# A change to a kernel

A Trainium2 kernel in raw Bass for eight cores. Each change is traced through the code before it is run; then its result is given, and at the end why.

## The inputs

From the reference program:

~~~python
kernel_name = 'mk_sandwich_d1_jaxref_1024_8fa582'
~~~

The reference program's inputs, by name, type and shape, before any split over the cores:

~~~text
L0_attn_x: float32 [8, 4096, 1024]
L0_ffn_slot_init: float32 [64, 1024]
L0_ffn_w1: float32 [2048, 512]
L0_ffn_b1: float32 [512]
L0_ffn_w2: float32 [512, 64]
L0_ffn_b2: float32 [64]
L0_ffn_tau: float32 [1]
L0_ffn_Wih: float32 [3072, 1024]
L0_ffn_Whh: float32 [3072, 1024]
L0_ffn_bih: float32 [3072]
L0_ffn_bhh: float32 [3072]
L0_ffn_wq: float32 [1024, 256]
L0_ffn_bq: float32 [256]
L0_ffn_wk: float32 [1024, 256]
L0_ffn_bk: float32 [256]
L0_ffn_wv: float32 [1024, 1024]
L0_ffn_bv: float32 [1024]
L0_ffn_ln_g: float32 [1024]
L0_ffn_ln_b: float32 [1024]
L0_ffn_wvp: float32 [1024, 1024]
L0_ffn_bvp: float32 [1024]
L0_ffn_wo: float32 [1024, 1024]
L0_ffn_bo: float32 [1024]
~~~

## The kernel

This version passes the check below.

~~~python
import numpy as np
import ml_dtypes
import concourse.bass as bass
import concourse.mybir as mybir
from concourse.bass_utils import run_bass_kernel_spmd
from contextlib import ExitStack
F32 = mybir.dt.float32
BF16 = mybir.dt.bfloat16
AF = mybir.ActivationFunctionType
OP = mybir.AluOpType
AX = mybir.AxisListType.X
P = 128
NT = 32
NP = NT // 2
D = 1024
H = 512
NS = 64
DQ = 256
EPS = 1e-5
NCORES = 8
NX1 = 5
NX3 = 8
GC = 4
NW = 2
NMID = 4
NSL = NW + NMID
NCHUNK = 52
NG = NCHUNK // GC
ROWS = ("bhr", "bhz", "bhn", "bir", "biz", "bin", "bv", "bvp", "g", "b", "bo")
NROW = 2 * len(ROWS)
SELECT = {"r": ("bhr", "bir"), "z": ("bhz", "biz"), "hn": ("bhn",), "in": ("bin",), "bv": ("bv",),
          "bvp": ("bvp",), "g": ("g",), "b": ("b",), "bo0": 0, "bo1": 1}
NSEL = len(SELECT)
BY_TILE = ("stats", "make_x1", "cumsum", "sq_c", "scale2", "make_x2", "sq_x", "make_x3", "trans",
           "evac_t", "slot_in")
ORDER = [
    ("hidden_b", -2), ("top", -3), ("sq_x", -1), ("stats", 6), ("sq_c", 1), ("shift", -3),
    ("make_x2", 0), ("trans", -2), ("hidden_a", -2), ("exps", -3), ("weigh", -3), ("scale2", 1),
    ("sq_x", 0), ("cumsum", 2), ("make_x3", -1), ("slot_in", -8), ("slot_in", -7), ("make_x1", 3),
    ("make_x2", 1), ("gelu_b", -2), ("evac_t", -2), ("make_x3", 0), ("gelu_a", -2), ("stats", 7),
    ("sq_c", 2), ("scale2", 2), ("trans", -1), ("logits", -2), ("cumsum", 3), ("evac_t", -1),
    ("make_x1", 4),
]
class Lane:
    def __init__(self, sem):
        self.sem = sem
        self.count = 0
        self.ops = []
        self.reached = {}
    def _need(self, need):
        out = []
        for tok in need:
            if tok is None:
                continue
            sem, val = tok
            if self.reached.get(id(sem), 0) < val:
                self.reached[id(sem)] = val
                out.append(tok)
        return out
    def put(self, fn, *need):
        w = self._need(need)
        self.count += 1
        self.ops.append((w, fn, self.sem, 1))
        return (self.sem, self.count)
    def quiet(self, fn, *need):
        self.ops.append((self._need(need), fn, None, 0))
    def dma(self, sem, fn, *need):
        self.ops.append((self._need(need), fn, sem, 16))
        return (sem, 16)
    def wait(self, *need):
        self.ops.append((self._need(need), None, None, 0))
    def play(self, eng):
        for waits, fn, sem, inc in self.ops:
            for s, v in waits:
                eng.wait_ge(s, v)
            if fn is None:
                continue
            ins = fn(eng)
            if sem is not None:
                ins.then_inc(sem, inc)
def _build():
    nc = bass.Bass("TRN2", target_bir_lowering=False)
    def din(name, shp, dt=F32):
        return nc.dram_tensor(name, shp, dt, kind="ExternalInput").ap()
    x_d = din("x", [NT * P, D])
    out_d = nc.dram_tensor("out", [NT * P, D], F32, kind="ExternalOutput").ap()
    w1a_d = din("w1a", [P, 8 * H])
    w1b_d = din("w1b", [P, 8 * H])
    w2_d = din("w2", [P, 4 * NS])
    b1_d = din("b1", [H])
    b2_d = din("b2", [NS])
    tau_d = din("tau", [1])
    st_d = din("slotT", [P, 8 * NS])
    spk_d = din("slotP", [P, H])
    whh_d = din("whh", [3, P, 8 * D])
    wmid_d = din("wmid", [NG, P, GC * D])
    rows_d = din("rows", [NROW, H])
    bqk_d = din("bqk", [P, 4])
    wbf_d = nc.dram_tensor("wbf", [NG, P, GC * D], BF16, kind="Internal").ap()
    cmat_d = din("c_mat", [P, 4 * P], BF16)
    ce2_d = din("c_e2", [P, NT])
    cps_d = din("c_ps", [P, P])
    csel_d = din("c_sel", [NS, NSEL * P], BF16)
    x_r = x_d.rearrange("(j p) c -> p j c", p=P)
    out_r = out_d.rearrange("(j p) c -> p j c", p=P)
    def row(ap, n, parts):
        return ap.rearrange("(o j) -> o j", o=1).broadcast_to((parts, n))
    es = ExitStack()
    with es:
        sbt = lambda name, shp, dt=F32: es.enter_context(nc.sbuf_tensor(name, shp, dt))
        nsem = [0]
        def sem(name):
            nsem[0] += 1
            return es.enter_context(nc.semaphore(f"{name}_{nsem[0]}"))
        PE, DV, AC, PO = (Lane(sem(n)) for n in ("pe", "dv", "ac", "po"))
        SP = Lane(None)
        sb_x = sbt("sb_x", [P, NT * D])
        cmat = sbt("cmat", [P, 4 * P], BF16)
        c_e2 = sbt("ce2", [P, NT])
        alpha = sbt("alpha", [P, NT * NS], BF16)
        gh = sbt("gh", [P, 3 * H])
        sT = sbt("sT", [P, 8 * NS], BF16)
        w2 = sbt("w2_s", [P, 4 * NS], BF16)
        b2b = sbt("b2b", [P, NS])
        mv = sbt("mv", [P, NT * 2])
        nm = sbt("nm", [P, NT])
        r1 = sbt("r1", [P, NT])
        sq = sbt("sqs", [P, NT])
        s2 = sq
        vr = sbt("vr", [P, NT])
        r3 = vr
        half = sbt("half", [P, 4])
        tmp = sbt("tmp", [P, 8])
        smT = sbt("smT", [P, 8], BF16)
        smf = sbt("smf", [P, 8])
        crow = sbt("crow", [P, H], BF16)
        brow = sbt("brow", [NS, H], BF16)
        csel = sbt("csel", [NS, NSEL * P], BF16)
        tau = sbt("tau_s", [P, 1])
        itau = sbt("itau", [P, 1])
        bn6 = sbt("bn6", [P, 24])
        wsl = sbt("wsl", [P, NW * GC * D], BF16)
        tri, upr, one, eye = (cmat[:, k * P:(k + 1) * P] for k in range(4))
        R0 = es.enter_context(nc.psum_tensor("R0", [P, D], F32))
        R1 = es.enter_context(nc.psum_tensor("R1", [P, D], F32))
        R2 = es.enter_context(nc.psum_tensor("R2", [P, D], F32))
        R3 = es.enter_context(nc.psum_tensor("R3", [P, D], F32))
        RR = [R0, R1, R2, R3]
        SI = R2[:, 0:H]
        XB = R2[:, H:D].bitcast(BF16)
        BA = R3[:, 0:H]
        BB = R3[:, H:D]
        ea = ExitStack()
        sba = lambda name, shp, dt=F32: ea.enter_context(nc.sbuf_tensor(name, shp, dt))
        x1b = sba("x1b", [P, NX1 * D], BF16)
        w1a = sba("w1a_s", [P, 8 * H], BF16)
        junk = sba("junk", [P, D], BF16)
        xT = sba("xT", [P, 8 * 2 * P], BF16)
        htb = sba("htb", [P, 4 * 2 * P], BF16)
        x3b = sba("x3b_s", [P, NX3 * D], BF16)
        Lb = sba("Lb", [P, 2 * 4 * NS])
        db = sba("db", [P, 4 * NS])
        eb = db
        m8 = sba("m8", [P, 2 * 32])
        zb = sba("zb", [P, 4])
        rz = sba("rz", [P, 4])
        w1b = x3b[:, 4 * D:4 * D + 8 * H]
        rowf = x3b[0:NS, 3 * D:4 * D].bitcast(F32)
        b1r = Lb[0:NS, 0:H]
        xtail = sb_x[:, 24 * D:32 * D].bitcast(BF16)
        whh_at = (xtail[:, 0:8 * D], xtail[:, 8 * D:16 * D], wsl[:])
        def xs(j):
            return sb_x[:, j * D:(j + 1) * D]
        def x1s(j):
            return x1b[:, (j % NX1) * D:(j % NX1 + 1) * D]
        def x3s(j):
            return x3b[:, (j % NX3) * D:(j % NX3 + 1) * D]
        xTv = xT[:].rearrange("p (c t k) -> p c t k", t=2, k=P)
        kc = SP.dma(sem("c"), lambda s: s.dma_start(out=cmat[:], in_=cmat_d))
        xin = {}
        def load_x(a, n, *need):
            k = SP.dma(sem("x"), lambda s: s.dma_start(
                out=sb_x[:, a * D:(a + n) * D].rearrange("p (j c) -> p j c", c=D),
                in_=x_r[:, a:a + n, :]), *need)
            for j in range(a, a + n):
                xin[j] = k
        def gdma(name, out, in_, *need):
            return PO.dma(sem(name), lambda g: g.dma_start(out=out, in_=in_), *need)
        kst = gdma("st", sT[:], st_d)
        krz0 = PO.put(lambda g: g.memset(rowf, 0.0))
        khalf = PO.put(lambda g: g.memset(half[:], -0.5))
        kcz = PO.put(lambda g: g.memset(crow[:], 0.0))
        kbz = PO.put(lambda g: g.memset(brow[:], 0.0))
        load_x(0, 2)
        ke2 = SP.dma(sem("e2"), lambda s: s.dma_start(out=c_e2[:], in_=ce2_d))
        ktau = SP.dma(sem("tau"), lambda s: s.dma_start(out=tau[:], in_=row(tau_d, 1, P)))
        kb1 = SP.dma(sem("b1"), lambda s: s.dma_start(out=b1r, in_=row(b1_d, H, NS)))
        kb2 = SP.dma(sem("b2"), lambda s: s.dma_start(out=b2b[:], in_=row(b2_d, NS, P)))
        load_x(2, 2)
        krow = [SP.dma(sem("rows"), lambda s, o=o: s.dma_start(out=rowf[o:o + NROW, :], in_=rows_d), krz0)
                for o in (0, 32)]
        ksel = SP.dma(sem("sel"), lambda s: s.dma_start(out=csel[:], in_=csel_d))
        for a in range(4, 24, 2):
            load_x(a, 2)
        kw1a = gdma("w1a", w1a[:], w1a_d, xin[0])
        kw1b = gdma("w1b", w1b, w1b_d)
        kw2 = gdma("w2", w2[:], w2_d)
        kwh = {}
        t = DV.put(lambda v: v.tensor_reduce(smf[:], sT[:].rearrange("p (c s) -> p c s", s=NS),
                                             axis=AX, op=OP.add), kst)
        ksm = DV.put(lambda v: v.tensor_scalar(smT[:], smf[:], 1.0 / NS, None, op0=OP.mult), t)
        kst1, kr1, kx1, kC, kq, ks2, kx2, kv, kr3, kx3 = ({} for _ in range(10))
        kT, kxT, khA, khB, kgA, kgB, kL, kLe, kmx, kd, ke, kal, ksi, kag = ({} for _ in range(14))
        tt = {}
        def stats(j):
            b = bn6[:, (j % 2) * 12:(j % 2) * 12 + 12]
            DV.put(lambda v: v.bn_stats(b[:, 0:6], sb_x[:, j * D:j * D + H]), xin[j])
            t = DV.put(lambda v: v.bn_stats(b[:, 6:12], sb_x[:, j * D + H:(j + 1) * D]))
            kag[j] = DV.put(lambda v: v.bn_aggr(mv[:, 2 * j:2 * j + 2], b), t)
            n = 2 if j in (1, 3) else 4 if j > 3 and j % 4 == 3 else 0
            if not n:
                return
            a = j - n + 1
            mvp = mv[:, 2 * a:2 * j + 2].rearrange("p (t k) -> p t k", k=2)
            kn = DV.put(lambda v: v.tensor_scalar(nm[:, a:j + 1], mvp[:, :, 0], -1.0, None, op0=OP.mult), kag[j])
            t = PO.put(lambda g: g.tensor_scalar(r1[:, a:j + 1], mvp[:, :, 1], EPS, 1.0,
                                                 op0=OP.add, op1=OP.mult), kag[j])
            kr = PO.put(lambda g: g.tensor_tensor(r1[:, a:j + 1], r1[:, a:j + 1], half[:, 0:n],
                                                  op=OP.pow), t, khalf)
            for q in range(a, j + 1):
                kst1[q], kr1[q] = kn, kr
        def make_x1(j):
            kx1[j] = PO.put(lambda g: g.tensor_scalar(x1s(j), xs(j), nm[:, j:j + 1], r1[:, j:j + 1],
                                                      op0=OP.add, op1=OP.mult),
                            kr1[j], kst1[j], kC.get(j - NX1 + 2))
        def cumsum(j):
            R = RR[j % 2]
            first = j < 2
            if j >= 2:
                for h in range(2):
                    PE.quiet(lambda e, h=h: e.matmul(R[:, h * H:(h + 1) * H], upr, x1s(j - 2)[:, h * H:(h + 1) * H],
                                                     start=False, stop=False, skip_group_check=True),
                             kx1[j - 2], kx2[j - 2], kq[j - 2])
            if j >= 1:
                for h in range(2):
                    PE.quiet(lambda e, h=h: e.matmul(R[:, h * H:(h + 1) * H], one, x1s(j - 1)[:, h * H:(h + 1) * H],
                                                     start=(j == 1), stop=False, skip_group_check=True),
                             kx1[j - 1], kc)
            PE.quiet(lambda e: e.matmul(R[:, 0:H], tri, x1s(j)[:, 0:H], start=(j == 0), stop=True,
                                        skip_group_check=True), kx1[j], kc)
            kC[j] = PE.put(lambda e: e.matmul(R[:, H:D], tri, x1s(j)[:, H:D], start=(j == 0), stop=True,
                                              skip_group_check=True))
        def sq_c(j):
            kq[j] = AC.put(lambda a: a.activation(junk[:], RR[j % 2][:], AF.Square, scale=1.0 / 32.0,
                                                  accum_out=sq[:, j:j + 1]), kC[j], tt.get("junk"))
            tt["junk"] = kq[j]
        def scale2(j):
            t = PO.put(lambda g: g.tensor_tensor(s2[:, j:j + 1], sq[:, j:j + 1], c_e2[:, j:j + 1], op=OP.add),
                       kq[j], ke2)
            ks2[j] = PO.put(lambda g: g.tensor_tensor(s2[:, j:j + 1], s2[:, j:j + 1], half[:, 0:1], op=OP.pow), t)
        def make_x2(j):
            kx2[j] = DV.put(lambda v: v.scalar_tensor_tensor(xs(j), RR[j % 2][:], s2[:, j:j + 1], xs(j),
                                                             op0=OP.mult, op1=OP.add), ks2[j], kx1[j])
        def sq_x(j):
            kv[j] = AC.put(lambda a: a.activation(junk[:], xs(j), AF.Square, bias=nm[:, j:j + 1],
                                                  accum_out=vr[:, j:j + 1]), kx2[j], tt.get("junk"))
            tt["junk"] = kv[j]
        def make_x3(j):
            t = PO.put(lambda g: g.tensor_scalar(r3[:, j:j + 1], vr[:, j:j + 1], 1.0 / D, EPS,
                                                 op0=OP.mult, op1=OP.add), kv[j])
            t = PO.put(lambda g: g.tensor_tensor(r3[:, j:j + 1], r3[:, j:j + 1], half[:, 0:1], op=OP.pow), t)
            kx3[j] = PO.put(lambda g: g.tensor_scalar(x3s(j), xs(j), nm[:, j:j + 1], r3[:, j:j + 1],
                                                      op0=OP.add, op1=OP.mult),
                            t, kx2[j], ksi.get(j - NX3), kT.get(j - NX3), kc0 if 4 <= j < NX3 else None,
                            *(kbr if j == 3 else ()))
        def trans(j):
            for dc in range(8):
                fn = lambda e, dc=dc: e.transpose(XB[:, dc * P:(dc + 1) * P],
                                                  x3s(j)[:, dc * P:(dc + 1) * P], eye)
                if dc < 7:
                    PE.quiet(fn, kx3[j], kxT.get(j - 1))
                else:
                    kT[j] = PE.put(fn)
        def evac_t(j):
            kxT[j] = DV.put(lambda v: v.tensor_copy(xTv[:, :, j % 2, :],
                                                    XB.rearrange("p (c k) -> p c k", k=P)),
                            kT[j], khA.get(j // 2 - 1), khB.get(j // 2 - 1))
        def hidden(i, bank, jcs, out, *need):
            for q, jc in enumerate(jcs):
                ob = bank[:, q * 2 * P:(q + 1) * 2 * P]
                for dc in range(8):
                    PE.quiet(lambda e, jc=jc, dc=dc, ob=ob, q=q: e.matmul(
                        ob, w1a[:, dc * H + jc * P:dc * H + (jc + 1) * P],
                        xT[:, dc * 2 * P:(dc + 1) * 2 * P], start=(q == 0 and dc == 0), stop=False,
                        skip_group_check=True), kxT[2 * i], kxT[2 * i + 1], kw1a, *need)
                out[i] = PE.put(lambda e, jc=jc, ob=ob: e.matmul(
                    ob, crow[:, jc * P:(jc + 1) * P], one.unsqueeze(1).broadcast_to((P, 2, P)),
                    start=False, stop=True, skip_group_check=True), *kcr)
        def hidden_a(i):
            hidden(i, BA, (0, 1), khA, kLe.get(i - 1))
        def hidden_b(i):
            hidden(i, BB, (2, 3), khB, kgB.get(i - 1), tt.get("ghB"))
        def gelu_a(i):
            kgA[i] = AC.put(lambda a: a.activation(htb[:, 0:H], BA, AF.Gelu), khA[i], kL.get(i - 1))
        def gelu_b(i):
            kgB[i] = AC.put(lambda a: a.activation(htb[:, H:D], BB, AF.Gelu), khB[i], kL.get(i - 1))
        def logits(i):
            for t2 in range(2):
                for jc in range(4):
                    fn = lambda e, t2=t2, jc=jc: e.matmul(
                        BA[:, t2 * NS:(t2 + 1) * NS], htb[:, jc * 2 * P + t2 * P:jc * 2 * P + (t2 + 1) * P],
                        w2[:, jc * NS:(jc + 1) * NS], start=(t2 == 0 and jc == 0), stop=(jc == 3),
                        skip_group_check=True)
                    if t2 == 1 and jc == 3:
                        kL[i] = PE.put(fn)
                    else:
                        PE.quiet(fn, kgA[i], kgB[i], kw2)
        def Lg(k):
            return Lb[:, (k % 2) * 4 * NS:(k % 2 + 1) * 4 * NS]
        def m8g(k, r):
            v = m8[:, (k % 2) * 32:(k % 2 + 1) * 32].rearrange("p (t k) -> p t k", k=8)
            return v[:, :, r:r + 1].broadcast_to((P, 4, NS))
        def by4(ap):
            return ap.rearrange("p (t s) -> p t s", s=NS)
        def top(i):
            k, o = i // 2, (i % 2) * 2 * NS
            lo = Lg(k)[:, o:o + 2 * NS]
            kLe[i] = DV.put(lambda v: v.tensor_tensor(
                lo.rearrange("p (t s) -> p t s", s=NS), BA[:, 0:2 * NS].rearrange("p (t s) -> p t s", s=NS),
                b2b[:].unsqueeze(1).broadcast_to((P, 2, NS)), op=OP.add), kL[i], kb2, kal.get(4 * k - 5))
            for t2 in range(2):
                q = (k % 2) * 32 + (i % 2) * 16 + 8 * t2
                kmx[i] = DV.put(lambda v, t2=t2, q=q: v.max(out=m8[:, q:q + 8], in_=lo[:, t2 * NS:(t2 + 1) * NS]),
                                kLe[i])
        def shift(i):
            if i % 2:
                k = i // 2
                kd[k] = DV.put(lambda v: v.tensor_tensor(by4(db[:]), by4(Lg(k)), m8g(k, 0), op=OP.subtract),
                               kmx[i], ke.get(k - 1))
        def exps(i):
            if i % 2:
                k = i // 2
                AC.quiet(lambda a: a.preload_act_table(AF.Exp))
                ke[k] = AC.put(lambda a: a.activation(eb[:], db[:], AF.Exp, scale=itau[:]), kd[k], kit,
                               kal.get(4 * k - 1))
                if k < NT // 4 - 1:
                    AC.quiet(lambda a: a.preload_act_table(AF.Gelu))
        def weigh(i):
            if i % 2:
                k = i // 2
                m = DV.put(lambda v: v.tensor_tensor(by4(Lg(k)), by4(Lg(k)), m8g(k, 7), op=OP.is_ge), kd[k])
                t = DV.put(lambda v: v.tensor_tensor(eb[:], eb[:], Lg(k), op=OP.mult), ke[k], m)
                t = DV.put(lambda v: v.tensor_reduce(zb[:], by4(eb[:]), axis=AX, op=OP.add), t)
                t = DV.put(lambda v: v.reciprocal(rz[:], zb[:]), t)
                t = DV.put(lambda v: v.tensor_tensor(
                    by4(alpha[:, 4 * k * NS:4 * (k + 1) * NS]), by4(eb[:]),
                    rz[:].unsqueeze(2).broadcast_to((P, 4, NS)), op=OP.mult), t)
                for q in range(4 * k, 4 * k + 4):
                    kal[q] = t
        def slot_in(j):
            for dc in range(8):
                fn = lambda e, dc=dc: e.matmul(SI[:, dc * NS:(dc + 1) * NS], x3s(j)[:, dc * P:(dc + 1) * P],
                                               alpha[:, j * NS:(j + 1) * NS], start=(j == 0 and dc == 0),
                                               stop=(j == NT - 1), skip_group_check=True)
                if dc < 7:
                    PE.quiet(fn, kal[j], kx3[j])
                else:
                    ksi[j] = PE.put(fn)
        kgh = {}
        def add_rows(out, what, first=True, *need):
            k = list(SELECT).index(what)
            return PE.put(lambda e: e.matmul(out, csel[:, k * P:(k + 1) * P], brow[:], start=first, stop=False,
                                             skip_group_check=True), ksel, *kbr, *need)
        def gate_h(g, bank, *need):
            add_rows(bank, ("r", "z", "hn")[g], True, *need)
            for dc in range(8):
                for h in range(2):
                    fn = lambda e, dc=dc, h=h: e.matmul(
                        bank[h * NS:(h + 1) * NS, :], sT[:, dc * NS:(dc + 1) * NS],
                        whh_at[g][:, dc * D + h * H:dc * D + (h + 1) * H], start=False, stop=(dc == 7),
                        skip_group_check=True)
                    if dc == 7 and h == 1:
                        t = PE.put(fn)
                    else:
                        PE.quiet(fn, kwh[g], kst, *need)
            kgh[g] = AC.put(lambda a: a.activation(gh[:, g * H:(g + 1) * H], bank, AF.Identity), t)
            return t
        def const_sum():
            for dc in range(8):
                fn = lambda e, dc=dc: e.matmul(
                    SI[0:NS, :], smT[:, dc:dc + 1].broadcast_to((P, NS)), w1b[:, dc * H:(dc + 1) * H],
                    start=(dc == 0), stop=(dc == 7))
                if dc < 7:
                    PE.quiet(fn, kw1b, ksm)
            return PE.put(fn)
        def const_row():
            t = DV.put(lambda v: v.tensor_tensor(b1r, SI[0:NS, :], b1r, op=OP.add), kc0, kb1)
            a = DV.put(lambda v: v.tensor_copy(crow[0:1, :], b1r[0:1, :]), t, kcz)
            h = DV.put(lambda v: v.tensor_copy(htb[32:33, 0:H], b1r[32:33, :]), t)
            b = DV.put(lambda v: v.tensor_tensor(crow[32:33, :], b1r[32:33, :], htb[32:33, 0:H], op=OP.subtract),
                       h, kcz)
            return a, b
        def bias_rows():
            a = DV.put(lambda v: v.tensor_copy(brow[0:32, :], rowf[0:32, :]), kbz, *krow)
            h = DV.put(lambda v: v.tensor_copy(htb[32:64, H:D], rowf[32:64, :]), *krow)
            b = DV.put(lambda v: v.tensor_tensor(brow[32:64, :], rowf[32:64, :], htb[32:64, H:D], op=OP.subtract),
                       h, kbz)
            return a, b
        def tau_row():
            t = DV.put(lambda v: v.tensor_reduce(tmp[:, 0:1], tau[:], axis=AX, op=OP.max,
                                                 apply_absolute_value=True), ktau)
            t = DV.put(lambda v: v.tensor_scalar(tmp[:, 1:2], tmp[:, 0:1], 0.1, None, op0=OP.add), t)
            return DV.put(lambda v: v.reciprocal(itau[:], tmp[:, 1:2]), t)
        AC.quiet(lambda a: a.preload_act_table(AF.Gelu))
        STAGE = dict(stats=stats, make_x1=make_x1, cumsum=cumsum, sq_c=sq_c, scale2=scale2, make_x2=make_x2,
                     sq_x=sq_x, make_x3=make_x3, trans=trans, evac_t=evac_t, slot_in=slot_in, hidden_a=hidden_a,
                     hidden_b=hidden_b, gelu_a=gelu_a, gelu_b=gelu_b, logits=logits, top=top, shift=shift,
                     exps=exps, weigh=weigh)
        WHH_AT = {1: 0, 3: 1, 5: 2}
        GATE_AT = {5: 0, 8: 1, 11: 2}
        CAST_AT = {8: (2,), 9: (3,), 10: (4,), 11: (5,), 12: (7, 9), 13: (11,), 14: (6,)}
        def slot(g):
            w = g % NSL
            return (wsl[:, w * GC * D:(w + 1) * GC * D] if w < NW else
                    msl[:, (w - NW) * GC * D:(w - NW + 1) * GC * D])
        DN = R1[:, 0:NS]
        def weight_sum(tiles):
            for j in tiles:
                t = PE.put(lambda e, j=j: e.matmul(DN, one, alpha[:, j * NS:(j + 1) * NS], start=(j == 0),
                                                   stop=(j == NT - 1), skip_group_check=True), kal[j], kx2[NT - 1])
            return t
        tw = {}
        kcast = {}
        for i in range(-4, NP + 6):
            if i in GATE_AT:
                g = GATE_AT[i]
                t = gate_h(g, BB, kgB[i - 3])
                tt["ghB"] = kgh[g]
                if g < 2:
                    load_x(24 + 4 * g, 2, t)
                    load_x(26 + 4 * g, 2, t)
                else:
                    tt["slots"] = t
            if i == 1:
                kbr = bias_rows()
                kit = tau_row()
            if i == 2:
                kc0 = const_sum()
                kcr = const_row()
            if i in WHH_AT:
                g = WHH_AT[i]
                kwh[g] = gdma("whh", whh_at[g], whh_d[g], *((kc0,) if g == 2 else ()))
            if i in CAST_AT:
                for g in CAST_AT[i]:
                    kcast[g] = gdma("cast", wbf_d[g], wmid_d[g])
            if i == 12:
                for g in range(NW):
                    tw[g] = gdma("wm", slot(g), wmid_d[g], tt["slots"])
            if i == NP + 2:
                weight_sum(range(0, NT - 4))
            if i == NP + 3:
                kdn = weight_sum(range(NT - 4, NT))
            for name, off in ORDER:
                n = 2 * i + off if name in BY_TILE else i + off
                if 0 <= n < (NT if name in BY_TILE else NP):
                    STAGE[name](n)
        ea.close()
        em = ExitStack()
        sbm = lambda name, shp, dt=F32: em.enter_context(nc.sbuf_tensor(name, shp, dt))
        msl = sbm("msl", [P, NMID * GC * D], BF16)
        spk = sbm("spk", [P, H])
        c_ps = sbm("cps", [P, P])
        aT = sbm("aT", [P, NP * P], BF16)
        siT = sbm("siT", [P, H], BF16)
        svd = sbm("svd", [P, D], BF16)
        snb = svd[:, 0:H]
        snT = svd[:, H:D]
        vb = siT
        svT = sbm("svT", [P, 8 * 2 * NS], BF16)
        svf = wsl[:, 4 * D:6 * D].bitcast(F32)
        dnr = sbm("dnr", [P, NS])
        qd = sbm("qd", [P, 2 * P], BF16)
        kTs = sbm("kTs", [P, 2 * NS], BF16)
        bqk = sbm("bqk_s", [P, 4])
        ebd = sbm("ebd", [P, P], BF16)
        ebT = sbm("ebT", [P, P], BF16)
        sm = sbm("smx", [P, 16])
        st3 = sbm("st3", [P, 4])
        last_c = kC[NT - 1]
        last_h = khA[NP - 1]
        last_l = kL[NP - 1]
        last_si = ksi[NT - 1]
        last_al = kal[NT - 1]
        last_sqx = kv[NT - 1]
        after_ab = (last_h, last_l, last_si, last_al, last_c, last_sqx)
        kuse = {}
        def wch(c):
            return slot(c // GC)[:, (c % GC) * D:(c % GC + 1) * D]
        def fetch(g):
            free = ((kuse[GC * (g - NSL) + GC - 1],) if g >= NSL else (last_c,) if g == NW else
                    (last_c, last_h) if g == NW + 1 else (last_h, last_l, last_sqx) if g == NW + 2 else after_ab)
            if g in kcast:
                tw[g] = SP.dma(sem("w"), lambda e: e.dma_start(out=slot(g), in_=wbf_d[g]), kcast[g], *free)
            else:
                tw[g] = gdma("w", slot(g), wmid_d[g], *free)
        for g in range(NW, NSL):
            fetch(g)
        stream = iter(range(NSL, NG))
        def feed(n):
            for _ in range(n):
                g = next(stream, None)
                if g is not None:
                    fetch(g)
        kspk = SP.dma(sem("spk"), lambda e: e.dma_start(out=spk[:], in_=spk_d), *after_ab)
        kps = SP.dma(sem("ps"), lambda e: e.dma_start(out=c_ps[:], in_=cps_d), *after_ab)
        kbqk = SP.dma(sem("bqk"), lambda e: e.dma_start(out=bqk[:], in_=bqk_d), *after_ab)
        t = DV.put(lambda v: v.tensor_scalar(dnr[:], DN, 1e-8, None, op0=OP.add), kdn, *after_ab)
        t = DV.put(lambda v: v.reciprocal(dnr[:], dnr[:]), t)
        ksiT = DV.put(lambda v: v.tensor_tensor(
            siT[:].rearrange("p (c s) -> p c s", s=NS), SI.rearrange("p (c s) -> p c s", s=NS),
            dnr[:].unsqueeze(1).broadcast_to((P, 8, NS)), op=OP.mult), t, last_si)
        AC.quiet(lambda a: a.preload_act_table(AF.Exp), last_al)
        kebd = DV.put(lambda v: v.memset(ebd[:], 0.0))
        def proj(bank, lhs, c0, klhs, rows, *need):
            if rows:
                add_rows(bank, rows, True, *need)
            for dc in range(8):
                for h in range(2):
                    fn = lambda e, dc=dc, h=h: e.matmul(
                        bank[h * NS:(h + 1) * NS, :], lhs[:, dc * NS:(dc + 1) * NS],
                        wch(c0 + dc)[:, h * H:(h + 1) * H], start=(dc == 0 and not rows), stop=(dc == 7),
                        skip_group_check=True)
                    if h == 1:
                        kuse[c0 + dc] = PE.put(fn)
                    else:
                        PE.quiet(fn, tw[(c0 + dc) // GC], klhs, *need)
            return kuse[c0 + 7]
        G_R, G_Z, G_N = BA, BB, R0[:, 0:H]
        kr = proj(G_R, siT, 0, ksiT, None, kLe[NP - 1])
        feed(2)
        pr = gh[:, 0:H]
        pz = gh[:, H:D]
        hn = gh[:, D:D + H]
        t = DV.put(lambda v: v.tensor_tensor(pr, G_R, pr, op=OP.add), kr, kgh[0])
        t = AC.put(lambda a: a.activation(pr, pr, AF.Tanh, scale=0.5), t)
        khn = DV.put(lambda v: v.scalar_tensor_tensor(hn, pr, 1.0, hn, op0=OP.add, op1=OP.mult), t, kgh[2])
        kz = proj(G_Z, siT, 8, ksiT, None, kgB[NP - 1])
        feed(2)
        t = DV.put(lambda v: v.tensor_tensor(pz, G_Z, pz, op=OP.add), kz, kgh[1])
        kzt = AC.put(lambda a: a.activation(pz, pz, AF.Tanh, scale=0.5), t)
        kzs = DV.put(lambda v: v.scalar_tensor_tensor(spk[:], pz, 1.0, spk[:], op0=OP.add, op1=OP.mult), kzt, kspk)
        komz = DV.put(lambda v: v.tensor_scalar(pz, pz, -0.5, 0.5, op0=OP.mult, op1=OP.add), kzs)
        kaT = {}
        def alpha_t(q):
            PT = R0[:, H:D].bitcast(BF16)
            for k in range(4):
                fn = lambda e, k=k: e.transpose(PT[:, k * P:(k + 1) * P],
                                                alpha[:, (4 * q + k) * P:(4 * q + k + 1) * P], eye)
                if k < 3:
                    PE.quiet(fn, kal[8 * q + 7], kx2[NT - 2], kaT.get(q - 1))
                else:
                    t = PE.put(fn)
            kaT[q] = AC.put(lambda a: a.activation(aT[:, 4 * q * P:4 * (q + 1) * P], PT[:, 0:4 * P], AF.Identity),
                            t, *after_ab)
        for q in range(4):
            alpha_t(q)
        kn = proj(G_N, siT, 16, ksiT, "in", kx2[NT - 2])
        feed(2)
        t = DV.put(lambda v: v.scalar_tensor_tensor(hn, hn, 0.5, G_N, op0=OP.mult, op1=OP.add), kn, khn)
        kgn = t
        t = AC.put(lambda a: a.activation(hn, hn, AF.Tanh), t)
        t = DV.put(lambda v: v.tensor_tensor(hn, hn, pz, op=OP.mult), t, komz)
        ksn = DV.put(lambda v: v.scalar_tensor_tensor(snb, spk[:], 0.5, hn, op0=OP.mult, op1=OP.add), t, kzs, *after_ab)
        ksnf = DV.put(lambda v: v.scalar_tensor_tensor(hn, spk[:], 0.5, hn, op0=OP.mult, op1=OP.add), ksn)
        def turn(dst, src, ksrc, dup=1):
            for k in range(4):
                fn = lambda e, k=k: e.transpose(XB[:, k * P:(k + 1) * P], src[:, k * P:(k + 1) * P], eye)
                if k < 3:
                    PE.quiet(fn, ksrc, *tt["xb"])
                else:
                    t = PE.put(fn)
            xv = XB[:, 0:4 * P].rearrange("p (k h s) -> p k h s", h=2, s=NS)
            view = lambda u: dst.rearrange("p (h k u s) -> p k h u s", h=2, k=4, u=dup)[:, :, :, u, :]
            tt["xb"] = [DV.put(lambda v: v.tensor_copy(view(0), xv), t)]
            if dup == 2:
                tt["xb"].append(AC.put(lambda a: a.activation(view(1), xv, AF.Identity), t, tt["xb"][0]))
            return tt["xb"]
        tt["xb"] = [kxT[NT - 1]]
        ksnT = turn(snT, snb, ksn)
        QK = R0[:, 0:H]
        for m in range(4):
            for dc in range(8):
                c = 24 + dc // 2
                o = (dc % 2) * H + m * P
                fn = lambda e, m=m, dc=dc, c=c, o=o: e.matmul(
                    QK[:, m * NS:(m + 1) * NS], wch(c)[:, o:o + P], snT[:, dc * NS:(dc + 1) * NS],
                    start=(m == 0 and dc == 0), stop=(dc == 7), skip_group_check=True)
                if m == 3 and dc % 2 == 1:
                    kuse[c] = PE.put(fn)
                else:
                    PE.quiet(fn, tw[c // GC], *ksnT, kgn)
        kqk = kuse[27]
        feed(1)
        for kc2 in range(2):
            tq = DV.put(lambda v, k=kc2: v.tensor_scalar(
                qd[:, k * P:(k + 1) * P].rearrange("p (u s) -> p u s", s=NS),
                QK[:, k * NS:(k + 1) * NS].unsqueeze(1).broadcast_to((P, 2, NS)), bqk[:, k:k + 1], 1.0 / 16.0,
                op0=OP.add, op1=OP.mult), kqk, kbqk)
            tk = DV.put(lambda v, k=kc2: v.tensor_scalar(
                kTs[:, k * NS:(k + 1) * NS], QK[:, (2 + k) * NS:(3 + k) * NS], bqk[:, 2 + k:3 + k], None,
                op0=OP.add), kqk, kbqk)
        SC = R1[:, H:H + NS]
        for k in range(2):
            fn = lambda e, k=k: e.matmul(SC, qd[:, k * P:(k + 1) * P], kTs[:, k * NS:(k + 1) * NS],
                                         start=(k == 0), stop=(k == 1))
            if k == 0:
                PE.quiet(fn, tq, tk, kx2[NT - 1])
            else:
                t = PE.put(fn)
        t = DV.put(lambda v: v.tensor_reduce(sm[:, 0:1], SC, axis=AX, op=OP.max), t)
        t = DV.put(lambda v: v.tensor_scalar(sm[:, 1:2], sm[:, 0:1], -1.0, None, op0=OP.mult), t)
        for h in range(2):
            te = AC.put(lambda a, h=h: a.activation(
                ebd[h * NS:(h + 1) * NS, h * NS:(h + 1) * NS], SC[h * NS:(h + 1) * NS, :], AF.Exp,
                bias=sm[h * NS:(h + 1) * NS, 1:2], accum_out=sm[h * NS:(h + 1) * NS, 2:3]), t, kebd)
        krz = DV.put(lambda v: v.reciprocal(sm[:, 3:4], sm[:, 2:3]), te)
        t = PE.put(lambda e: e.transpose(XB[:, 0:P], ebd[:], eye), te, *tt["xb"])
        kebT = DV.put(lambda v: v.tensor_copy(ebT[:], XB[:, 0:P]), t)
        tt["xb"] = [kebT]
        kvp = proj(BA, snT, 28, ksnT[0], "bv", kr, khn)
        feed(2)
        kvb = AC.put(lambda a: a.activation(vb[:], BA, AF.Identity), kvp, kn)
        kav = PE.put(lambda e: e.matmul(BB, ebT[:], vb[:], start=True, stop=True), kebT, kvb, kzt)
        GB, BB2 = SI, R1[:, 0:H]
        kgg = add_rows(GB, "g", True, ksiT)
        kgg = add_rows(BB2, "b", True, ksiT)
        yv = pr
        t = DV.put(lambda v: v.scalar_tensor_tensor(yv, BB, sm[:, 3:4], hn, op0=OP.mult, op1=OP.add), kav, krz, ksnf)
        t = DV.put(lambda v: v.bn_stats(bn6[:, 0:6], yv), t)
        t = DV.put(lambda v: v.bn_aggr(st3[:, 0:2], bn6[:, 0:6]), t)
        t = DV.put(lambda v: v.tensor_tensor(st3[:, 2:3], st3[:, 0:1], st3[:, 0:1], op=OP.mult), t)
        PSM = R1[:, H:H + 3]
        t = PE.put(lambda e: e.matmul(PSM, c_ps[:], st3[:, 0:3], start=True, stop=True), t, kps)
        t = DV.put(lambda v: v.tensor_copy(sm[:, 4:7], PSM), t)
        ta = DV.put(lambda v: v.tensor_scalar(sm[:, 7:8], sm[:, 4:5], -1.0, None, op0=OP.mult), t)
        tb_ = DV.put(lambda v: v.scalar_tensor_tensor(sm[:, 8:9], sm[:, 4:5], sm[:, 7:8], sm[:, 6:7],
                                                      op0=OP.mult, op1=OP.add), ta)
        t = DV.put(lambda v: v.scalar_tensor_tensor(sm[:, 9:10], sm[:, 5:6], EPS, sm[:, 8:9],
                                                    op0=OP.add, op1=OP.add), tb_)
        kyr = PO.put(lambda g: g.tensor_tensor(sm[:, 10:11], sm[:, 9:10], half[:, 0:1], op=OP.pow), t)
        t = DV.put(lambda v: v.scalar_tensor_tensor(yv, yv, sm[:, 7:8], GB, op0=OP.add, op1=OP.mult), ta, kgg)
        kyn = DV.put(lambda v: v.scalar_tensor_tensor(snb, yv, sm[:, 10:11], BB2, op0=OP.mult, op1=OP.add),
                     t, kyr, kgg)
        kynT = turn(siT[:], snb, kyn)
        ksv = proj(BA, siT, 36, kynT[0], "bvp", kvb)
        feed(1)
        ksvb = AC.put(lambda a: a.activation(vb[:], BA, AF.Identity), ksv)
        ksvT = turn(svT[:], vb, ksvb, dup=2)
        S2 = R0
        for h in range(2):
            add_rows(S2[:, h * H:(h + 1) * H], f"bo{h}", True, tk, kaT[3])
        for dc in range(8):
            for h in range(2):
                fn = lambda e, dc=dc, h=h: e.matmul(
                    S2[:, h * H:(h + 1) * H], svT[:, dc * P:(dc + 1) * P], wch(44 + dc)[:, h * H:(h + 1) * H],
                    start=False, stop=(dc == 7), skip_group_check=True)
                if dc == 7 and h == 1:
                    ks2v = PE.put(fn)
                else:
                    PE.quiet(fn, tw[(44 + dc) // GC], *ksvT)
        t = AC.put(lambda a: a.activation(svf, S2[:], AF.Identity, accum_out=sm[:, 11:12]), ks2v, *after_ab)
        t = DV.put(lambda v: v.tensor_scalar(sm[:, 12:13], sm[:, 11:12], -1.0 / D, None, op0=OP.mult), t)
        ksvd = DV.put(lambda v: v.tensor_scalar(svd[:], svf, sm[:, 12:13], None, op0=OP.add), t)
        kP, kf = {}, {}
        sout = []
        for j in range(NT + 1):
            if j < NT:
                R = RR[j % 4]
                r = (j % 2) * NS
                for h in range(2):
                    fn = lambda e, h=h, R=R, r=r, j=j: e.matmul(
                        R[:, h * H:(h + 1) * H], aT[r:r + NS, (j // 2) * P:(j // 2 + 1) * P],
                        svd[r:r + NS, h * H:(h + 1) * H], start=True, stop=True)
                    if h == 0:
                        PE.quiet(fn, ksvd, kaT[j // 8], kf.get(j - 4))
                    else:
                        kP[j] = PE.put(fn)
                junk2 = svT
                t = AC.put(lambda a, R=R, j=j: a.activation(junk2[:], R[:], AF.Square, scale=1.0 / 32.0,
                                                            accum_out=sq[:, j:j + 1]),
                           kP[j], tt["junk"] if j else ks2v)
                tt["junk"] = t
                t = PO.put(lambda g, j=j: g.tensor_scalar(s2[:, j:j + 1], sq[:, j:j + 1], EPS, 1.0,
                                                          op0=OP.add, op1=OP.mult), t)
                ks2[j] = PO.put(lambda g, j=j: g.tensor_tensor(s2[:, j:j + 1], s2[:, j:j + 1], half[:, 0:1],
                                                               op=OP.pow), t)
                kf[j] = DV.put(lambda v, R=R, j=j: v.scalar_tensor_tensor(
                    xs(j), R[:], s2[:, j:j + 1], xs(j), op0=OP.mult, op1=OP.add), ks2[j])
                sout.append(SP.dma(sem("out"), lambda s, j=j: s.dma_start(out=out_r[:, j, :], in_=xs(j)), kf[j]))
        SP.wait(*sout)
        em.close()
        blk = es.enter_context(nc.Block())
        @blk.sync
        def _(s):
            SP.play(s)
        @blk.gpsimd
        def _(g):
            PO.play(g)
        @blk.vector
        def _(v):
            DV.play(v)
        @blk.scalar
        def _(a):
            AC.play(a)
        @blk.tensor
        def _(e):
            PE.play(e)
    return nc
def _consts():
    tri = np.triu(np.ones((P, P)))
    cm = np.concatenate([tri, np.ones((P, P)) - tri, np.ones((P, P)), np.eye(P)], axis=1)
    t = np.arange(NT * P, dtype=np.float64).reshape(NT, P).T
    e2 = (EPS * (t + 1.0) ** 2).astype(np.float32)
    k = np.arange(P) % NS
    ps = (0.5 * (k[:, None] == k[None, :])).astype(np.float32)
    sel = np.zeros((NS, NSEL, P))
    for k, what in enumerate(SELECT.values()):
        for base in (0, 32):
            if isinstance(what, int):
                sel[base + 2 * ROWS.index("bo") + what, k, :] = 1.0
                continue
            for name in what:
                for h in range(2):
                    sel[base + 2 * ROWS.index(name) + h, k, h * NS:(h + 1) * NS] = 1.0
    sel = sel.reshape(NS, NSEL * P).astype(ml_dtypes.bfloat16)
    return cm.astype(ml_dtypes.bfloat16), np.ascontiguousarray(e2), ps, sel
def _chunks(w):
    return np.ascontiguousarray(w.reshape(8, P, w.shape[1]))
def kernel(**inputs):
    nc = _build()
    f = {k.replace("L0_ffn_", ""): np.ascontiguousarray(np.asarray(v, dtype=np.float32))
         for k, v in inputs.items()}
    x = f["L0_attn_x"]
    cm, e2, ps, sel = _consts()
    pm = lambda w: np.ascontiguousarray(w.reshape(-1, P, w.shape[1]).transpose(1, 0, 2).reshape(P, -1))
    wihT = f["Wih"].T
    whhT = f["Whh"].T
    wqk = np.concatenate([f["wq"], f["wk"]], axis=1)
    wmid = np.concatenate(
        [_chunks(np.ascontiguousarray(wihT[:, g * D:(g + 1) * D])) for g in range(3)]
        + [wqk.reshape(4, 2, P, H).transpose(0, 2, 1, 3).reshape(4, P, D)]
        + [_chunks(f[k]) for k in ("wv", "wvp", "wo")], axis=0)
    shared = {
        "w1a": pm(f["w1"][:D]), "w1b": pm(f["w1"][D:]), "w2": pm(f["w2"]),
        "b1": f["b1"], "b2": f["b2"], "tau": f["tau"],
        "slotT": pm(np.ascontiguousarray(f["slot_init"].T)),
        "slotP": np.concatenate([f["slot_init"][:, :H], f["slot_init"][:, H:]], axis=0),
        "whh": np.stack([pm(np.ascontiguousarray(whhT[:, g * D:(g + 1) * D])) for g in range(3)]),
        "wmid": np.ascontiguousarray(wmid.reshape(NG, GC, P, D).transpose(0, 2, 1, 3)).reshape(NG, P, GC * D),
        "rows": np.concatenate([f["bhh"], f["bih"]] + [f[k] for k in ("bv", "bvp", "ln_g", "ln_b", "bo")])
        .reshape(NROW, H),
        "bqk": np.ascontiguousarray(np.concatenate([f["bq"].reshape(2, P), f["bk"].reshape(2, P)]).T),
        "c_mat": cm, "c_e2": e2, "c_ps": ps, "c_sel": sel,
    }
    in_maps = [dict(shared, x=np.ascontiguousarray(x[c])) for c in range(NCORES)]
    res = run_bass_kernel_spmd(nc, in_maps, core_ids=list(range(NCORES)))
    return np.stack([r["out"] for r in res.results], axis=0)
~~~

## The check

Each version is built for the chip and then run in the instruction-level simulator with its race detector on. The run must end, and the outputs must be finite and agree with the reference within bounds. A version can fail by a data race, a semaphore race, a deadlock, NaN or inf, wrong values, a read of memory that it has not written, or a refusal by the build. The simulator fills memory that was never written with NaN and refuses most reads of bytes that still belong to an earlier tile.

## Change 1, to the kernel above

~~~diff
--- before.py
+++ after.py
@@ -19,6 +19,7 @@
 EPS = 1e-5
 NCORES = 8
 NX1 = 5
+NPAIRED = 12
 NX3 = 8
 GC = 4
 NW = 2
@@ -96,7 +97,6 @@
     wmid_d = din("wmid", [NG, P, GC * D])
     rows_d = din("rows", [NROW, H])
     bqk_d = din("bqk", [P, 4])
-    wbf_d = nc.dram_tensor("wbf", [NG, P, GC * D], BF16, kind="Internal").ap()
     cmat_d = din("c_mat", [P, 4 * P], BF16)
     ce2_d = din("c_e2", [P, NT])
     cps_d = din("c_ps", [P, P])
@@ -176,7 +176,6 @@
         def x3s(j):
             return x3b[:, (j % NX3) * D:(j % NX3 + 1) * D]
         xTv = xT[:].rearrange("p (c t k) -> p c t k", t=2, k=P)
-        kc = SP.dma(sem("c"), lambda s: s.dma_start(out=cmat[:], in_=cmat_d))
         xin = {}
         def load_x(a, n, *need):
             k = SP.dma(sem("x"), lambda s: s.dma_start(
@@ -186,25 +185,28 @@
                 xin[j] = k
         def gdma(name, out, in_, *need):
             return PO.dma(sem(name), lambda g: g.dma_start(out=out, in_=in_), *need)
+        def adma(name, out, in_, *need):
+            return AC.dma(sem(name), lambda a: a.dma_start(out=out, in_=in_), *need)
+        load_x(0, 2)
+        load_x(2, 2)
         kst = gdma("st", sT[:], st_d)
         krz0 = PO.put(lambda g: g.memset(rowf, 0.0))
         khalf = PO.put(lambda g: g.memset(half[:], -0.5))
         kcz = PO.put(lambda g: g.memset(crow[:], 0.0))
         kbz = PO.put(lambda g: g.memset(brow[:], 0.0))
-        load_x(0, 2)
-        ke2 = SP.dma(sem("e2"), lambda s: s.dma_start(out=c_e2[:], in_=ce2_d))
-        ktau = SP.dma(sem("tau"), lambda s: s.dma_start(out=tau[:], in_=row(tau_d, 1, P)))
-        kb1 = SP.dma(sem("b1"), lambda s: s.dma_start(out=b1r, in_=row(b1_d, H, NS)))
-        kb2 = SP.dma(sem("b2"), lambda s: s.dma_start(out=b2b[:], in_=row(b2_d, NS, P)))
-        load_x(2, 2)
-        krow = [SP.dma(sem("rows"), lambda s, o=o: s.dma_start(out=rowf[o:o + NROW, :], in_=rows_d), krz0)
-                for o in (0, 32)]
-        ksel = SP.dma(sem("sel"), lambda s: s.dma_start(out=csel[:], in_=csel_d))
-        for a in range(4, 24, 2):
-            load_x(a, 2)
+        kc = adma("c", cmat[:], cmat_d)
+        ke2 = adma("e2", c_e2[:], ce2_d)
+        krow = [adma("rows", rowf[o:o + NROW, :], rows_d, krz0) for o in (0, 32)]
+        ktau = adma("tau", tau[:], row(tau_d, 1, P), xin[0])
+        kb1 = adma("b1", b1r, row(b1_d, H, NS))
+        kb2 = adma("b2", b2b[:], row(b2_d, NS, P))
+        ksel = adma("sel", csel[:], csel_d, xin[2])
         kw1a = gdma("w1a", w1a[:], w1a_d, xin[0])
         kw1b = gdma("w1b", w1b, w1b_d)
         kw2 = gdma("w2", w2[:], w2_d)
+        load_x(4, 2, kw1a)
+        for a in range(6, 24, 2):
+            load_x(a, 2)
         kwh = {}
         t = DV.put(lambda v: v.tensor_reduce(smf[:], sT[:].rearrange("p (c s) -> p c s", s=NS),
                                              axis=AX, op=OP.add), kst)
@@ -217,7 +219,7 @@
             DV.put(lambda v: v.bn_stats(b[:, 0:6], sb_x[:, j * D:j * D + H]), xin[j])
             t = DV.put(lambda v: v.bn_stats(b[:, 6:12], sb_x[:, j * D + H:(j + 1) * D]))
             kag[j] = DV.put(lambda v: v.bn_aggr(mv[:, 2 * j:2 * j + 2], b), t)
-            n = 2 if j in (1, 3) else 4 if j > 3 and j % 4 == 3 else 0
+            n = (2 if j % 2 else 0) if j < NPAIRED else (4 if j % 4 == 3 else 0)
             if not n:
                 return
             a = j - n + 1
@@ -417,8 +419,7 @@
                      hidden_b=hidden_b, gelu_a=gelu_a, gelu_b=gelu_b, logits=logits, top=top, shift=shift,
                      exps=exps, weigh=weigh)
         WHH_AT = {1: 0, 3: 1, 5: 2}
-        GATE_AT = {5: 0, 8: 1, 11: 2}
-        CAST_AT = {8: (2,), 9: (3,), 10: (4,), 11: (5,), 12: (7, 9), 13: (11,), 14: (6,)}
+        GATE_AT = {5: 0, 7: 1, 9: 2}
         def slot(g):
             w = g % NSL
             return (wsl[:, w * GC * D:(w + 1) * GC * D] if w < NW else
@@ -430,7 +431,6 @@
                                                    stop=(j == NT - 1), skip_group_check=True), kal[j], kx2[NT - 1])
             return t
         tw = {}
-        kcast = {}
         for i in range(-4, NP + 6):
             if i in GATE_AT:
                 g = GATE_AT[i]
@@ -450,17 +450,25 @@
             if i in WHH_AT:
                 g = WHH_AT[i]
                 kwh[g] = gdma("whh", whh_at[g], whh_d[g], *((kc0,) if g == 2 else ()))
-            if i in CAST_AT:
-                for g in CAST_AT[i]:
-                    kcast[g] = gdma("cast", wbf_d[g], wmid_d[g])
-            if i == 12:
+            if i == 10:
                 for g in range(NW):
                     tw[g] = gdma("wm", slot(g), wmid_d[g], tt["slots"])
+            if i == NP:
+                tw[NW] = gdma("wm", x1b[:, 0:GC * D], wmid_d[NW], kC[NT - 1])
             if i == NP + 2:
                 weight_sum(range(0, NT - 4))
             if i == NP + 3:
                 kdn = weight_sum(range(NT - 4, NT))
             for name, off in ORDER:
+                if name == "stats" and 2 * i + 4 < NPAIRED:
+                    continue
+                if name == "stats" and 2 * i + 4 == NPAIRED:
+                    off -= 2
+                if (name, off) == ORDER[-1]:
+                    for j in ((2 * i + 4, 2 * i + 5) if 2 * i + 4 < NPAIRED else
+                              (NPAIRED + 2, NPAIRED + 3) if 2 * i + 4 == NPAIRED else ()):
+                        if j >= 0:
+                            stats(j)
                 n = 2 * i + off if name in BY_TILE else i + off
                 if 0 <= n < (NT if name in BY_TILE else NP):
                     STAGE[name](n)
@@ -497,13 +505,10 @@
         def wch(c):
             return slot(c // GC)[:, (c % GC) * D:(c % GC + 1) * D]
         def fetch(g):
-            free = ((kuse[GC * (g - NSL) + GC - 1],) if g >= NSL else (last_c,) if g == NW else
+            free = ((kuse[GC * (g - NSL) + GC - 1],) if g >= NSL else
                     (last_c, last_h) if g == NW + 1 else (last_h, last_l, last_sqx) if g == NW + 2 else after_ab)
-            if g in kcast:
-                tw[g] = SP.dma(sem("w"), lambda e: e.dma_start(out=slot(g), in_=wbf_d[g]), kcast[g], *free)
-            else:
-                tw[g] = gdma("w", slot(g), wmid_d[g], *free)
-        for g in range(NW, NSL):
+            tw[g] = gdma("w", slot(g), wmid_d[g], *free)
+        for g in range(NW + 1, NSL):
             fetch(g)
         stream = iter(range(NSL, NG))
         def feed(n):
~~~

### Trace

1. Hunks in order.
- `NPAIRED = 12` added.
- DRAM tensor `wbf_d` removed.
- `kc` leaves SP; `adma` issues `kc, ke2, krow, ktau, kb1, kb2, ksel` from ACT; `load_x(0,2)`, `load_x(2,2)` come first; `load_x(4,2)` waits `kw1a`.
- `stats` groups by 2 for j<12, by 4 after; touches `nm`, `r1`, `bn6`, `mv`.
- `GATE_AT` becomes {5,7,9}; touches `BB`, `gh`, `whh_at`, loads of x tiles 24..31. `CAST_AT`, `kcast` removed.
- `wm` loads into `wsl` move to i=10; a new DMA at i=16 writes `x1b[:, 0:GC*D]` as `tw[2]`.
- `stats` calls are re-placed in the ORDER loop.
- `fetch` uses `gdma` only and starts at g=3.

2. ACT DMAs. All seven copy with equal dtypes (`cmat`, `csel` BF16; the rest F32, `rowf` through its F32 bitcast), so no cast is asked of HWDGE. `Lane.dma` leaves `count` alone, so ACT tokens keep their values. Each DMA owns a semaphore. ACT waits on `krz0`, `xin[0]`, `xin[2]`, none of which depends on ACT. `kw1a` waits `xin[0]` only, so `load_x(4,2,kw1a)` forms no cycle. Consumers keep `kc`, `ke2`, `ksel`, `krow`, `kb1`, `kb2`, `ktau`.

3. Placement of `stats`. For i≤3 the ORDER entries are skipped, and before the last entry `make_x1(2i+4)` come stats(2i+4), stats(2i+5): i=-2 gives 0,1; i=3 gives 10,11. At i=4 offsets become 4,5: stats 12, 13, then 14, 15 before `make_x1(12)`. At i=5: 16,17; i=12: 30,31. Every tile is covered once. `make_x1(2i+3)` uses the pair made at the end of i-1: i=-1 tile 1, i=4 tile 11. Tile 12 needs the group 12..15, closed by stats(15) just before. `make_x1(16)` at the end of i=6 follows stats(19), as before. Keys exist.

4. `bn6` reuse: stats(j+2) writes the half that `bn_aggr(j)` read. Between them `bn_aggr(j+1)` waits on its `t`, a DVE count above `kag[j]`. That wait closes it for 12,13,14,15 in a row too. The `bn_stats` read of `xs(j)` precedes `make_x2(j)` through `kx1[j]`, `kr1`, `kag`.

5. Gates. i=7 needs `kgB[4]` (made at i=6) and `kwh[1]` (i=3); i=9 needs `kgB[6]` and `kwh[2]` (i=5). `hidden_b(i-2)` waits `tt["ghB"]`. `load_x(24,2)`, `load_x(26,2)` wait gate 0's last matmul, `load_x(28..30)` gate 1's; stats(24) is at i=9, stats(28) at i=11, both after. The `wsl` loads at i=10 wait `tt["slots"]`, set at i=9. `gh` writes are consumed through `kgh`. Closed.

6. The new DMA, write side. `kC[31]` is made by `cumsum` at i=14 offset 3, so the key exists at i=16. cumsum(31) is the last PE reader of `x1b`, and it waited `kx1[31]`, the last Pool write; the Trainium skill (TensorE: Matmul & The Clock Gate) states matmuls complete in program order. The overwrite of `x1b` is ordered. F32 to BF16 is a cast, issued from GpSimd, which is legal. POOL blocks on `kC[31]` at i=16; cumsum(31) needs only earlier Pool work, so no cycle.

7. The new DMA, read side. Chunks 8..11 are read by `proj(G_Z, siT, 8, ...)` as `wch(c)`, that is `slot(2)`; w=2 is not below NW, so `msl[:, 0:GC*D]`. The removed `fetch(2)` was the writer of those bytes under the name `msl`. Now the writer is `gdma("wm", x1b[:, 0:GC * D], ...)`. Do the bytes coincide? `x1b` is the first allocation after `ea = ExitStack()`, `msl` the first after `ea.close()`. The passing code's `free` lists confirm the overlay: slot 2 (columns 0..4D) waited `last_c` only; slot 3 (4D..8D) waited `last_c, last_h` (x1b's fifth tile and `w1a` at 5D..9D); slot 4 (8D..12D) waited `last_h, last_l, last_sqx` (`w1a`, `junk`, `xT` to 12D). So `msl` starts where `x1b` starts and the addresses agree. The matmuls wait `tw[2]`, so the data has landed and the values would be right by address.

8. Ownership of those bytes. Before the first read of `msl[:, 0:4D]`, is there any write under `msl`? `fetch` starts at g=3 (4D..8D). The next write to slot 2 is g=8 (8%6=2), fetched by the second `feed(2)` (the first fetches 6,7), which waits `kuse[11]`, after the G_Z reads. So the first read of `msl[:, 0:4D]` meets bytes last written through `x1b`, a tensor released at `ea.close()`. The check refuses most reads of bytes that still belong to an earlier tile. Every other overlay in the passing code differs: `w1b`, `rowf`, `xtail`, `svf`, `snb`, `vb` and the like are views of the same tensor they are written through, and the tensors allocated after `ea.close()`, `spk`, `aT`, `siT`, `svd` among them, are written under their own name first. This read is the only one across names, and it occurs on every schedule: the first matmul of `proj(G_Z)`, dc=0, h=0, reading `wch(8)[:, 0:H]`.

9. Removed cast path. Fetches for g=3..12 move from SP to POOL, so their waits now block POOL. Fetch 3..5 wait `last_c/last_h/last_l/after_ab`, all depending on loop work already queued on POOL. Fetch 6,7 wait `kuse[3]`, `kuse[7]` (G_R: needs `tw[0]`, `tw[1]`, `ksiT`). 8,9 wait `kuse[11]`, `kuse[15]`. 10,11 wait `kuse[19]`, `kuse[23]`. The `feed(1)` after QK fetches 12 on `kuse[27]`; later feeds are empty. The POOL op `kyr` comes after these and none of the `kuse` values needs it. QK needs `tw[6]`, issued earlier. No deadlock.

10. `svf = wsl[:, 4D:6D]` overlays slot 1, last filled by g=7 and read by chunks 28..31 before `ks2v` in PE order; slot 0 takes g=12. Unchanged by the diff. The waits lost with the cast path are only `kcast[g]`, which guarded `wbf_d`, now gone; slot 2's `last_c` survives as `kC[NT - 1]`. SBUF use does not grow.

11. Weighing. Queue changes, stats placement and gate moves close on explicit waits. The one fault is step 8: `proj(G_Z)` reads `msl[:, 0:4D]`, never written as `msl`, its bytes last written through the released `x1b`. It is certain on every schedule and nothing fails earlier. The remaining doubt is whether the ownership check tracks raw overlays by name; if it went by address alone, step 7 would give a pass. Forecast: a refused read of another tile's bytes.

Verdict before the run: it reads memory that it has not written, or goes out of bounds (chance of passing: 22 in 100).

### Result

The version read memory that it had not written, or went out of bounds.

~~~text
RuntimeError: Attempt to read data for sbuf tensor msl (id: 41) accessed memory that's potentially conflicting with
  - x1b (line 154, 
~~~

## Trying a fix

Step 8 found it: the message's reader `msl` (id: 41) and owner `x1b` (line 154) are its two names for slot 2; the text after "line 154," is cut. The repair can write as `msl` at the same queue place; a deferred `slot(NW)` does so.

~~~diff
--- before.py
+++ after.py
@@ -455,5 +455,5 @@
                     tw[g] = gdma("wm", slot(g), wmid_d[g], tt["slots"])
             if i == NP:
-                tw[NW] = gdma("wm", x1b[:, 0:GC * D], wmid_d[NW], kC[NT - 1])
+                tw[NW] = PO.dma(sem("wm"), lambda g: g.dma_start(out=slot(NW), in_=wmid_d[NW]), kC[NT - 1])
             if i == NP + 2:
                 weight_sum(range(0, NT - 4))
~~~

`play` calls the lambda after `msl` exists, so the early Pool DMA writes the bytes under the name that `proj(G_Z)` reads. It still waits for `kC[NT - 1]`, after the last use of `x1b`. The count and space total stay as they were. The remaining risk is a fault in the moved gates, `stats` calls or Pool fetches that the refused read hid; the waits in the code close those, so a pass is likely. Chance of passing: 91 in 100.

The patched version passed the check.

The run confirms that writing and reading group 2 as `msl` ends the refusal, and that no second fault hid behind it. It does not show equal start addresses, and the patched version was not run on a chip. Where the starts coincide, as likely, the DMA moves the same bytes after the same wait, so the patch only quiets the check. It gives up no overlap and no part of the change.

## Why change 1 failed

The rule comes from the check: most reads through one tensor are refused while their bytes still belong to an earlier one. In the kernel before the change, `fetch(2)` wrote `slot(2)` under `msl` before `proj(G_Z, siT, 8, ...)` read it.

Likely only the checker objects: `kC[NT - 1]` orders the write, `tw[2]` orders the read, and both tensors are first in their scopes, so their starts likely coincide (not run on a chip).

The trace in hindsight. The forecast before the first run was right, and step 8 decided it.

Step 2, "All seven copy": there are eight DMAs, since `krow` issues two. Step 9, "Fetches for g=3..12 move from SP to POOL": only 3, 4, 5, 6, 7, 9 and 11 move; 8, 10 and 12 were absent from `CAST_AT` and already used `gdma`.

Step 7 inferred equal start addresses from allocation order and the `free` lists; the message confirms an overlap, not equal starts, and the pass of the patched version does not show them either. The two results settle step 11's doubt: the simulator tracks ownership of raw overlays by tensor, and one `out=` operand written through the other name was enough to change the verdict.

To carry over. When a load is moved ahead of a scope change and aimed at the tensor that occupies the space earlier, check that the later reader goes through the same tensor as the writer. Matching addresses and correct waits do not satisfy the simulator's ownership check.
